# Carrier instructions after semaphore waits in all three phases, and the final layer norm's inverse square root moved to the vector engine

A Trainium2 kernel in raw Bass, reviewed for correctness before it was run.

## The reference

~~~python
import numpy as np
import jax
import jax.numpy as jnp
def _softmax(x, axis=-1):
    return jax.nn.softmax(x, axis=axis)
def _gelu(x):
    return jax.nn.gelu(x, approximate=True)
def _silu(x):
    return jax.nn.silu(x)
def _sigmoid(x):
    return jax.nn.sigmoid(x)
def _layernorm(x, axis=-1, eps=1e-05):
    m = jnp.mean(x, axis=axis, keepdims=True)
    v = jnp.var(x, axis=axis, keepdims=True)
    return (x - m) / jnp.sqrt(v + eps)
def _scatter_add(tgt, idx, src, axis=0):
    return tgt.at[idx].add(src)
def _segment_sum(src, seg, n):
    return jax.ops.segment_sum(src, seg, n)
kernel_name = 'mk_xattn_ffn_d1_seqx_r4_12dc73'
def setup_inputs(seed: int=0):
    np.random.seed(seed)
    _w = jnp.asarray
    def _rec_inputs():
        import jax
        import jax.numpy as jnp
        _rk = jax.random.key(seed)
        x = 7.22e-05 + 1 * jax.random.normal(jax.random.fold_in(_rk, 1), (32, 128, 256), jnp.float32)
        _lenS = 128 - jax.random.randint(jax.random.fold_in(_rk, 7), (32,), 0, max(1, 128 // 4) + 1, jnp.int32)
        _lenS2 = 128 - jax.random.randint(jax.random.fold_in(_rk, 8), (32,), 0, max(1, 128 // 4) + 1, jnp.int32)
        _ctx_768P = jax.random.normal(jax.random.fold_in(_rk, 11), (32, 16, 192), jnp.float32)
        _ctx_768c = jax.random.dirichlet(jax.random.fold_in(_rk, 511), 0.3 * jnp.ones((16,), jnp.float32), (32, 128))
        _ctx_768t = jnp.einsum('bsk,bkd->bsd', _ctx_768c, _ctx_768P)
        _ctx_768t = _ctx_768t * jax.lax.rsqrt(jnp.mean(jnp.square(_ctx_768t)) + 1e-12) * 0.953939
        ctx_768 = 2.09791e-05 + 1.00001 * (_ctx_768t + 0.3 * jax.random.normal(jax.random.fold_in(_rk, 611), (32, 128, 192), jnp.float32))
        return (x, ctx_768)
    x, ctx_768 = _rec_inputs()
    def _L0_xattn_setup():
        import jax, jax.numpy as jnp
        import numpy as np
        HEADS = 16
        DIM_HEAD = 64
        key = jax.random.key(seed)
        ks = jax.random.split(key, 7)
        B, Nq, Dq = (4, 512, 256)
        Nk, Dc = (256, 192)
        inner = HEADS * DIM_HEAD
        sq = 1.0 / np.sqrt(Dq)
        sc = 1.0 / np.sqrt(Dc)
        si = 1.0 / np.sqrt(inner)
        return {'x': jax.random.normal(ks[0], (B, Nq, Dq), dtype=jnp.float32), 'context': jax.random.normal(ks[1], (B, Nk, Dc), dtype=jnp.float32), 'Wq': jax.random.normal(ks[2], (Dq, inner), dtype=jnp.float32) * sq, 'Wk': jax.random.normal(ks[3], (Dc, inner), dtype=jnp.float32) * sc, 'Wv': jax.random.normal(ks[4], (Dc, inner), dtype=jnp.float32) * sc, 'Wo': jax.random.normal(ks[5], (inner, Dq), dtype=jnp.float32) * si, 'bo': jax.random.normal(ks[6], (Dq,), dtype=jnp.float32) * 0.01}
    _L0_xattn_all = _L0_xattn_setup()
    _L0_xattn_in = {k: v for k, v in _L0_xattn_all.items() if k in ('Wq', 'Wk', 'Wv', 'Wo', 'bo')}
    del _L0_xattn_all
    def _L0_ffn_setup():
        import jax, jax.numpy as jnp
        import numpy as np
        D = 256
        H = 1024
        E = 8
        B = 2
        T = 512
        LN_EPS = 1e-05
        def _layer_norm(r, gamma, beta):
            mu = jnp.mean(r, axis=-1, keepdims=True)
            var = jnp.mean(jnp.square(r - mu), axis=-1, keepdims=True)
            return (r - mu) * jax.lax.rsqrt(var + LN_EPS) * gamma + beta
        key = jax.random.key(seed)
        ks = jax.random.split(key, 9)
        s_in = 1.0 / np.sqrt(D)
        s_hid = 1.0 / np.sqrt(H)
        x = jax.random.normal(ks[0], (B, T, D), dtype=jnp.float32)
        Wg = jax.random.uniform(ks[1], (D, E), jnp.float32, -s_in, s_in)
        bg = jax.random.uniform(ks[2], (E,), jnp.float32, -s_in, s_in)
        W1 = jax.random.uniform(ks[3], (E, D, H), jnp.float32, -s_in, s_in)
        b1 = jax.random.uniform(ks[4], (E, H), jnp.float32, -s_in, s_in)
        W2 = jax.random.uniform(ks[5], (E, H, D), jnp.float32, -s_hid, s_hid)
        b2 = jax.random.uniform(ks[6], (E, D), jnp.float32, -s_hid, s_hid)
        gamma = jnp.ones((D,), jnp.float32)
        beta = jnp.zeros((D,), jnp.float32)
        return {'x': x, 'Wg': Wg, 'bg': bg, 'W1': W1, 'b1': b1, 'W2': W2, 'b2': b2, 'gamma': gamma, 'beta': beta}
    _L0_ffn_all = _L0_ffn_setup()
    _L0_ffn_in = {k: v for k, v in _L0_ffn_all.items() if k in ('Wg', 'bg', 'W1', 'b1', 'W2', 'b2', 'gamma', 'beta')}
    del _L0_ffn_all
    return {'x': x, 'ctx_768': ctx_768, 'L0_xattn_Wq': _L0_xattn_in['Wq'], 'L0_xattn_Wk': _L0_xattn_in['Wk'], 'L0_xattn_Wv': _L0_xattn_in['Wv'], 'L0_xattn_Wo': _L0_xattn_in['Wo'], 'L0_xattn_bo': _L0_xattn_in['bo'], 'L0_ffn_Wg': _L0_ffn_in['Wg'], 'L0_ffn_bg': _L0_ffn_in['bg'], 'L0_ffn_W1': _L0_ffn_in['W1'], 'L0_ffn_b1': _L0_ffn_in['b1'], 'L0_ffn_W2': _L0_ffn_in['W2'], 'L0_ffn_b2': _L0_ffn_in['b2'], 'L0_ffn_gamma': _L0_ffn_in['gamma'], 'L0_ffn_beta': _L0_ffn_in['beta']}
def reference(x, ctx_768, L0_xattn_Wq, L0_xattn_Wk, L0_xattn_Wv, L0_xattn_Wo, L0_xattn_bo, L0_ffn_Wg, L0_ffn_bg, L0_ffn_W1, L0_ffn_b1, L0_ffn_W2, L0_ffn_b2, L0_ffn_gamma, L0_ffn_beta):
    import jax
    import jax.numpy as jnp
    def _L0_xattn_ref(x, context, Wq, Wk, Wv, Wo, bo):
        import jax, jax.numpy as jnp
        import numpy as np
        HEADS = 16
        DIM_HEAD = 64
        B, Nq, _ = x.shape
        Nk = context.shape[1]
        h, dh = (HEADS, DIM_HEAD)
        q = (x @ Wq).reshape(B, Nq, h, dh)
        k = (context @ Wk).reshape(B, Nk, h, dh)
        v = (context @ Wv).reshape(B, Nk, h, dh)
        scale = 1.0 / jnp.sqrt(jnp.asarray(dh, dtype=x.dtype))
        scores = jnp.einsum('bqhd,bkhd->bhqk', q, k) * scale
        attn = jax.nn.softmax(scores, axis=-1)
        out = jnp.einsum('bhqk,bkhd->bqhd', attn, v).reshape(B, Nq, h * dh)
        return out @ Wo + bo
    def _L0_ffn_ref(x, Wg, bg, W1, b1, W2, b2, gamma, beta):
        import jax, jax.numpy as jnp
        import numpy as np
        D = 256
        H = 1024
        E = 8
        B = 2
        T = 512
        LN_EPS = 1e-05
        def _layer_norm(r, gamma, beta):
            mu = jnp.mean(r, axis=-1, keepdims=True)
            var = jnp.mean(jnp.square(r - mu), axis=-1, keepdims=True)
            return (r - mu) * jax.lax.rsqrt(var + LN_EPS) * gamma + beta
        logits = jnp.einsum('btd,de->bte', x, Wg) + bg
        top2_vals, top2_idx = jax.lax.top_k(logits, 2)
        scores = jax.nn.softmax(top2_vals, axis=-1)
        onehot = jax.nn.one_hot(top2_idx, E, dtype=x.dtype)
        combine = jnp.einsum('btk,btke->bte', scores, onehot)
        h = jnp.einsum('btd,edh->bteh', x, W1) + b1[None, None]
        h = jax.nn.gelu(h, approximate=False)
        y = jnp.einsum('bteh,ehd->bted', h, W2) + b2[None, None]
        out = jnp.einsum('bted,bte->btd', y, combine)
        return _layer_norm(x + out, gamma, beta)
    x = x + _L0_xattn_ref(_layernorm(x, axis=-1), ctx_768, L0_xattn_Wq, L0_xattn_Wk, L0_xattn_Wv, L0_xattn_Wo, L0_xattn_bo)
    x = x + _L0_ffn_ref(_layernorm(x, axis=-1), L0_ffn_Wg, L0_ffn_bg, L0_ffn_W1, L0_ffn_b1, L0_ffn_W2, L0_ffn_b2, L0_ffn_gamma, L0_ffn_beta)
    return x
_drawn_inputs = setup_inputs
def setup_inputs(seed=0):
    import zlib
    import numpy as np
    out = dict(_drawn_inputs(seed))
    spreads = {'L0_ffn_gamma': (1.0, 0.2), 'L0_ffn_beta': (0.0, 0.1)}
    factors = {'L0_xattn_bo': 5.381, 'L0_ffn_bg': 4.153, 'L0_ffn_b1': 8.0, 'L0_ffn_b2': 8.0}
    for name, (base, spread) in spreads.items():
        noise = np.random.default_rng([zlib.crc32(name.encode()), seed]).standard_normal(out[name].shape)
        drawn = base * np.exp(spread * noise) if base else spread * noise
        out[name] = jnp.asarray(drawn.astype(out[name].dtype))
    for name, factor in factors.items():
        out[name] = (out[name] * factor).astype(out[name].dtype)
    return out
~~~

## The kernel before

This version passed the check below.

Parts that the change does not touch are left out, as marked.

~~~python
from contextlib import ExitStack
import concourse.bass as bass
from concourse import mybir
F32 = mybir.dt.float32
F32R = mybir.dt.float32r
BF16 = mybir.dt.bfloat16
I32 = mybir.dt.int32
U32 = mybir.dt.uint32
ALU = mybir.AluOpType
ACT = mybir.ActivationFunctionType
AX_X = mybir.AxisListType.X
P = 128
B, D, DC = 32, 256, 192
HEADS, DH = 16, 64
INNER = HEADS * DH
GB = 4
GT = GB * P
NG = B // GB
NM = INNER // P
KD = D // P
E, H = 8, 1024
KH = H // P
REGION = B * P + P
SLOTS = (2 * B * P + E * (P - 1)) // P + 1
RING = 2
WIDE = KD * H
TILE_BITS = 7
assert KD * H == KH * D and 1 << TILE_BITS == P
EPS = 1e-5
RSQRT_SEED = 0x5F3759DF
def pair_bank_order(gate):
    order = ["c0", "c1"] + [f"v{j}" for j in range(2 * GB)] + ["x0", "x1", "q0", "k0", "q1", "k1"]
    for m in range(NM):
        if m >= 2:
            order.append(f"o{m - 2}")
        if 1 <= m < NM - 1:
            order += [f"q{m + 1}", f"k{m + 1}"]
        if gate:
            order += ROUTING_STEPS.get(m, [])
    return order + [f"o{NM - 2}", f"o{NM - 1}"]
ROUTING_STEPS = {0: ["z0", "z1"], 2: ["logits"], 4: ["rank"]}
FIRST, LATER, LAST = pair_bank_order(False), pair_bank_order(True), ["z0", "z1", "logits", "rank"]
# ... lines 43 to 51 left out
def is_first(g):
    return isinstance(g, int) and g == 0
def build(nc, x, ctx_in, Wq, Wk, Wv, Wo, bo, Wg, bg, W1, b1, W2, b2, gamma, beta, out):
    x2_dram = nc.dram_tensor("x2_dram", (B * P, D), F32).ap()
    z_dram = nc.dram_tensor("z_dram", (B * P, D), F32).ap()
    routed_in = nc.dram_tensor("routed_in", (E * REGION + P, D), F32).ap()
    routed_out = nc.dram_tensor("routed_out", (SLOTS * P, D), F32).ap()
    with ExitStack() as whole:
        def keep(name, shape, dt):
            return whole.enter_context(nc.sbuf_tensor(name, shape, dt))
        ident = keep("ident", [P, P], F32)
        places_all = keep("places_all", [P, NG, GB, 2], U32)
        weights_all = keep("weights_all", [P, NG, GB, 2], F32)
        chosen_sum = keep("chosen_sum", [P, E], BF16)
        ones_b = keep("ones_b", [P, P], BF16)
        attention(nc, x, ctx_in, Wq, Wk, Wv, Wo, bo, Wg, bg, x2_dram, z_dram, routed_in,
                  ident, places_all, weights_all, chosen_sum, ones_b)
        experts(nc, W1, b1, W2, b2, routed_in, routed_out, ident, places_all, chosen_sum, ones_b)
        combine(nc, x2_dram, z_dram, routed_out, gamma, beta, places_all, weights_all, out)
class Links:
    def __init__(self, eng, sem, before=0):
        self.eng, self.sem, self.before, self.n = eng, sem, before, 0
    def __call__(self, ins):
        self.n += 1
        ins.then_inc(self.sem, 1)
        self.eng.wait_ge(self.sem, self.before + self.n)
def rsqrt_and_shift(nc, link, mv, t, rstd, shift):
    v, a = t[:, 0:GB], t[:, GB:2 * GB]
    link(nc.vector.tensor_scalar(v, mv[:, :, 1], EPS, None, ALU.add))
    link(nc.vector.tensor_scalar(a.bitcast(I32), v.bitcast(I32), 1, None, ALU.logical_shift_right))
    link(nc.vector.tensor_scalar(rstd.bitcast(I32), a.bitcast(I32), -1.0, float(RSQRT_SEED),
                                 ALU.mult, ALU.add))
    for _ in range(3):
        link(nc.vector.scalar_tensor_tensor(out=a, in0=rstd, scalar=-0.5, in1=rstd,
                                            op0=ALU.mult, op1=ALU.mult))
        link(nc.vector.tensor_tensor(a, a, v, ALU.mult))
        link(nc.vector.scalar_tensor_tensor(out=rstd, in0=a, scalar=1.5, in1=rstd,
                                            op0=ALU.add, op1=ALU.mult))
    return nc.vector.scalar_tensor_tensor(out=shift, in0=mv[:, :, 0], scalar=-1.0, in1=rstd,
                                          op0=ALU.mult, op1=ALU.mult)
def attention(nc, x, ctx_in, Wq, Wk, Wv, Wo, bo, Wg, bg, x2_dram, z_dram, routed_in,
              ident, places_all, weights_all, chosen_sum, ones_b):
    with ExitStack() as ctx:
        def sb(name, shape, dt=F32):
            return ctx.enter_context(nc.sbuf_tensor(name, shape, dt))
        def psum(name, shape):
            return ctx.enter_context(nc.psum_tensor(name, shape, F32))
        def sem(name):
            return ctx.enter_context(nc.semaphore(name))
# ... lines 101 to 159 left out
        block = ctx.enter_context(nc.Block())
        def take(eng, name, g):
            b, n = pair_bank(name, g)
            if not (isinstance(n, int) and n == 0):
                eng.wait_ge(free[b], n)
            return b
        def filled(eng, name, g):
            b, n = pair_bank(name, g)
            eng.wait_ge(full[b], n + 1)
            return b
        def drained(eng, name, g, taken=None):
            b, n = pair_bank(name, g)
            if b != taken:
                eng.wait_ge(free[b], n + 1)
        @block.sync
        def _(sp):
# ... lines 176 to 183 left out
            with sp.Fori(1, NG) as g:
# ... lines 185 to 189 left out
                sp.wait_ge(x2_ready, GB * g)
                sp.dma_start(x2_dram[bass.ds(row, GT), :].rearrange("(b p) d -> p b d", p=P), x2[:, :, :]).then_inc(x2_stored, 16)
                sp.wait_ge(z_ready, g)
                sp.dma_start(z_dram[bass.ds(row, GT), :].rearrange("(b p) d -> p b d", p=P), z[:, :, :]).then_inc(z_stored, 16)
            sp.wait_ge(x2_ready, GB * NG)
            last = (NG - 1) * GT
            sp.dma_start(x2_dram[last:last + GT, :].rearrange("(b p) d -> p b d", p=P), x2[:, :, :]).then_inc(x2_stored, 16)
            sp.wait_ge(z_ready, NG)
            sp.dma_start(z_dram[last:last + GT, :].rearrange("(b p) d -> p b d", p=P), z[:, :, :]).then_inc(z_stored, 16)
            sp.wait_ge(x2_stored, 16 * NG)
            sp.wait_ge(z_stored, 16 * NG)
        @block.gpsimd
        def _(pool):
            pool.memset(ident[:, :], 0.0).then_inc(const_step, 1)
            pool.memset(before[:, :], 1.0).then_inc(const_step, 1)
            pool.memset(ones_b[:, :], 1.0).then_inc(const_ready, 1)
            pool.iota(expert_no[:, :], [[1, E]], base=0, channel_multiplier=0,
                      allow_small_or_imprecise_dtypes=True).then_inc(const_ready, 1)
            pool.iota(region_at[:, :], [[REGION, E]], base=0, channel_multiplier=0,
                      allow_small_or_imprecise_dtypes=True).then_inc(const_ready, 1)
            pool.memset(chosen_sum[:, :], 0.0).then_inc(const_ready, 1)
            pool.wait_ge(const_step, 2)
            pool.affine_select(out=ident[:, :], in_=ident[:, :], compare_op=ALU.not_equal, fill=1.0,
                               base=0, pattern=[[-1, P]], channel_multiplier=1).then_inc(const_ready, 1)
            pool.affine_select(out=before[:, :], in_=before[:, :], compare_op=ALU.is_gt, fill=0.0,
                               base=0, pattern=[[1, P]], channel_multiplier=-1).then_inc(const_ready, 1)
            pool.wait_ge(small_in, 16 * 3)
            def group(g):
                pool.wait_ge(norm1_ready, g + 1)
                if not is_first(g):
                    pool.wait_ge(xT_hi_ready, g * 2)
                    pool.wait_ge(x2_ready, GB * g)
                pool.wait_ge(const_ready, 6)
                for b in range(GB):
                    last = pool.tensor_scalar(xn[:, b, :], xin[:, b, :], rstd1[:, b:b + 1], shift1[:, b:b + 1], ALU.mult, ALU.add)
                last.then_inc(xn_ready, 1)
                pool.tensor_tensor(x_bo[:, :, :], xin[:, :, :], bo_all[:, :].unsqueeze(1).to_broadcast([P, GB, D]),
                                   ALU.add).then_inc(x_used, 1)
            def normalise_out(g):
                pool.wait_ge(norm2_ready, g)
                if not (isinstance(g, int) and g == 1):
                    pool.wait_ge(z_stored, 16 * g - 16)
                    pool.wait_ge(scattered, (16 * 2 * GB) * g - 16 * 2 * GB)
                pool.wait_ge(const_ready, 6)
                for b in range(GB):
                    last = pool.tensor_scalar(z[:, b, :], x2[:, b, :], rstd2[:, b:b + 1], shift2[:, b:b + 1], ALU.mult, ALU.add)
                last.then_inc(z_ready, 1)
            def scatter(g, picks):
                pool.wait_ge(places_ready, g)
                pool.wait_ge(z_ready, 1)
                for b, k in picks:
                    pool.indirect_dma_start(
                        out=routed_in, out_offset=bass.IndirectOffsetOnAxis(ap=places[:, b, k:k + 1], axis=0),
                        in_=z[:, b, :], in_offset=None).then_inc(scattered, 16)
            def steps(g):
                for m in range(NM):
                    for a in range(2):
                        pool.wait_ge(rec_ready, g * (2 * NM) + 2 * m + a + 1)
                        pool.tensor_tensor(probs[:, m % 2, a, :, :], probs[:, m % 2, a, :, :],
                                           row_rec[:, a, :].unsqueeze(2).to_broadcast([P, GB, P]), ALU.mult).then_inc(p_ready, 1)
                    if m >= NM - GB and not is_first(g):
                        scatter(g, [(m - (NM - GB), k) for k in range(2)])
# ... lines 252 to 346 left out
        def _(dve):
# ... lines 348 to 356 left out
                nc.vector.tensor_tensor(wo_lo[:, :, :].rearrange("p k n -> p (k n)"), stage[:, 1, :],
                                        wo_hi[:, :, :].rearrange("p k n -> p (k n)").bitcast(F32), ALU.subtract).then_inc(w_ready, 1)
            def statistics(link, src):
                for b in range(GB):
                    i = nc.vector.bn_stats(stats[:, b, :], src[:, b, :])
                link(i)
                for b in range(GB):
                    i = nc.vector.bn_aggr(mv[:, b, :], stats[:, b, :])
                link(i)
            def norm1(g, link):
                dve.wait_ge(x_in, g * 16 + 16)
                if not is_first(g):
                    dve.wait_ge(x_used, g)
                statistics(link, xin)
                rsqrt_and_shift(nc, link, mv, tmp, rstd1[:, :], shift1[:, :]).then_inc(norm1_ready, 1)
            def norm2(g, link):
                dve.wait_ge(x2_ready, GB * g)
                if not (isinstance(g, int) and g == 1):
                    dve.wait_ge(z_ready, g - 1)
                statistics(link, x2)
                rsqrt_and_shift(nc, link, mv, tmp, rstd2[:, :], shift2[:, :]).then_inc(norm2_ready, 1)
            def outputs_lo(g, m):
                b = pair_bank(f"o{m}", g)[0]
# ... lines 380 to 382 left out
            def group(g, link):
# ... lines 384 to 402 left out
                for m in range(NM):
# ... lines 404 to 413 left out
                    for a in range(2):
# ... lines 415 to 417 left out
                        link(nc.vector.tensor_reduce(row_sum[:, a, :], probs[:, m % 2, a, :, :], AX_X, ALU.add))
                        nc.vector.reciprocal(row_rec[:, a, :], row_sum[:, a, :]).then_inc(rec_ready, 1)
                    if gate:
                        routing(g, m, link)
# ... lines 422 to 426 left out
                for b in range(GB):
                    dve.wait_ge(y_full, GB * g + b + 1)
                    nc.vector.tensor_tensor(x2[:, b, :], y_ps[:, b, 0:D], x_bo[:, b, :], ALU.add).then_inc(x2_ready, 1)
            def routing(g, m, link):
                if m == 2:
                    b = filled(dve, "logits", g)
                    i = nc.vector.tensor_tensor(logits[:, :, :], pair[:, b, 0:GB * E].rearrange("p (t e) -> p t e", e=E),
                                                bg_all[:, :].unsqueeze(1).to_broadcast([P, GB, E]), ALU.add)
                    i.then_inc(free[b], 1)
                    drained(dve, "logits", g)
                    for t in range(GB):
                        i = nc.vector.max(best[:, t, :], logits[:, t, :])
                    link(i)
                    nc.vector.tensor_tensor(gap[:, :], best[:, :, 1], best[:, :, 0], ALU.subtract).then_inc(gap_ready, 1)
                    for t in range(GB):
                        i = nc.vector.max_index(best_at[:, t, :], best[:, t, :], logits[:, t, :])
                    link(i)
                    link(nc.vector.tensor_copy(best_f[:, :, :], best_at[:, :, 0:2]))
                    link(nc.vector.tensor_tensor(picks[:, :, :, :], expert_no[:, :].unsqueeze(1).unsqueeze(1).to_broadcast([P, GB, 2, E]),
                                                 best_f[:, :, :].unsqueeze(3).to_broadcast([P, GB, 2, E]), ALU.is_equal))
                    link(nc.vector.tensor_tensor(chosen[:, :, :], picks[:, :, 0, :], picks[:, :, 1, :], ALU.add))
                    link(nc.vector.tensor_copy(sums[:, 0, :], chosen_sum[:, :]))
                    for t in range(1, GB):
                        link(nc.vector.tensor_tensor(sums[:, t, :], sums[:, t - 1, :], chosen[:, t - 1, :], ALU.add))
                    i = nc.vector.tensor_tensor(chosen_sum[:, :], sums[:, GB - 1, :], chosen[:, GB - 1, :], ALU.add)
                    i.then_inc(chosen_ready, 1)
                if m == 4:
# ... lines 454 to 463 left out
                    i = nc.vector.tensor_copy(places[:, :, :], place_f[:, :, :])
                    i.then_inc(places_ready, 1)
                    nc.vector.tensor_copy(places_all[:, bass.ds(g - 1, 1), :, :].rearrange("p g t k -> p (g t) k"), place_f[:, :, :])
                    dve.wait_ge(odds_ready, g)
# ... lines 468 to 483 left out
        def _(pe):
# ... lines 485 to 601 left out
            def routing(g, m):
                if m == 0:
                    pe.wait_ge(z_ready, g)
                    for k in range(KD):
                        b = take(pe, f"z{k}", g)
# ... lines 607 to 617 left out
                if m == 4:
                    pe.wait_ge(chosen_ready, g)
                    b = take(pe, "rank", g)
                    for t in range(GB):
                        mm(pair[:, b, t * E:t * E + E], before[:, :], chosen[:, t, :], start=True, stop=False)
                        i = mm(pair[:, b, t * E:t * E + E], ones_b[:, :], sums[:, t, :], start=False, stop=True)
                    i.then_inc(full[b], 1)
            pe.wait_ge(const_ready, 6)
            pe.wait_ge(small_in, 48)
            group(0)
            with pe.Fori(1, NG) as g:
                group(g)
            routing(NG, 0)
            routing(NG, 2)
            routing(NG, 4)
LINKS_PER_GROUP = 75
def experts(nc, W1, b1, W2, b2, routed_in, routed_out, ident, places_all, chosen_sum, ones_b):
    with ExitStack() as ctx:
        def sb(name, shape, dt=F32):
            return ctx.enter_context(nc.sbuf_tensor(name, shape, dt))
        def psum(name, shape):
            return ctx.enter_context(nc.psum_tensor(name, shape, F32))
        def sem(name):
            return ctx.enter_context(nc.semaphore(name))
# ... lines 642 to 680 left out
        block = ctx.enter_context(nc.Block())
        def from_table(eng, table, s, top):
            return eng.value_load(table[0:1, bass.ds(s, 1)], min_val=0, max_val=top)
        @block.sync
        def _(sp):
            sp.dma_start(w1_first[:, :].rearrange("p (k h) -> p k h", k=KD), W1[0].rearrange("(k p) h -> p k h", p=P)).then_inc(first_in[0], 16)
            sp.dma_start(w2_first[:, :].rearrange("p (k d) -> p k d", k=KH), W2[0].rearrange("(k p) d -> p k d", p=P)).then_inc(first_in[1], 16)
            sp.wait_ge(zeros_ready, 1)
            sp.dma_start(routed_in[E * REGION:E * REGION + P, :], zeros[:, :]).then_inc(padded, 16)
            sp.wait_ge(pads_ready, 1)
            with sp.Fori(0, E) as e:
                row = from_table(sp, pad_row, e, E * REGION - P)
                sp.dma_start(routed_in[bass.ds(row, P), :], zeros[:, :]).then_inc(padded, 16)
            sp.wait_ge(slots_ready, 1)
            sp.wait_ge(padded, 16 * (E + 1))
            for s in range(2):
                row = from_table(sp, x_row, s, E * REGION)
                sp.dma_start(tile[:, s, :], routed_in[bass.ds(row, P), :]).then_inc(tile_in[s], 16)
            def load(s, j):
                row = from_table(sp, x_row, sp.snap(s + 2), E * REGION)
                sp.wait_ge(rt_full, s + 1)
                sp.dma_start(tile[:, j, :], routed_in[bass.ds(row, P), :]).then_inc(tile_in[j], 16)
            def store(s, j):
                row = s * P if isinstance(s, int) else sp.snap(s * P)
                sp.wait_ge(y_ready, s + 1)
                sp.dma_start(routed_out[bass.ds(row, P), :], y[:, j, :]).then_inc(y_stored[j], 16)
            load(0, 0)
            load(1, 1)
# ... lines 709 to 713 left out
            for s in range(SLOTS - 4, SLOTS):
                store(s, s % 2)
            sp.wait_ge(y_stored[0], 16 * (SLOTS // 2))
            sp.wait_ge(y_stored[1], 16 * (SLOTS // 2))
        @block.gpsimd
        def _(pool):
            def load_weights(e):
                one = bass.ds(e, 1)
                pool.dma_start(w1_stage[:, :].rearrange("p (k h) -> p k h", k=KD), W1[one, :, :].rearrange("a (k p) h -> p (a k) h", p=P)).then_inc(w1_in, 16)
                pool.dma_start(w2_stage[:, :].rearrange("p (k d) -> p k d", k=KH), W2[one, :, :].rearrange("a (k p) d -> p (a k) d", p=P)).then_inc(w2_in, 16)
            def load_biases(e, r):
                one = bass.ds(e, 1)
                pool.dma_start(b1_all[:, r * H:r * H + H], b1[one, :].to_broadcast([P, H])).then_inc(b_in, 16)
                pool.dma_start(b2_all[:, r * D:r * D + D], b2[one, :].to_broadcast([P, D])).then_inc(b_in, 16)
            load_weights(1)
            pool.memset(zeros[:, :], 0.0).then_inc(zeros_ready, 1)
# ... lines 730 to 735 left out
            load_biases(1, 1)
            def split(e, r):
                at = slice(r * WIDE, r * WIDE + WIDE)
                for n, (hi, lo, stage, came, ready) in enumerate(((w1_hi, w1_lo, w1_stage, w1_in, w1_ready),
                                                                  (w2_hi, w2_lo, w2_stage, w2_in, w2_ready))):
                    pool.wait_ge(came, 16 * e)
                    pool.tensor_scalar(hi[:, at], stage[:, :], 1.0, 0.0, ALU.mult, ALU.add).then_inc(w_hi_done, 1)
                    pool.wait_ge(b_in, 32 * e + 32)
                    pool.wait_ge(w_hi_done, 2 * e - 1 + n)
                    pool.tensor_tensor(lo[:, at], stage[:, :], hi[:, at].bitcast(F32), ALU.subtract).then_inc(ready, 1)
            def weights(e, r, more):
                done = from_table(pool, end_slot, pool.snap(e - RING) if not isinstance(e, int) else e - RING, SLOTS)
                pool.wait_ge(y_ready, done)
                load_biases(e, r)
                split(e, r)
                if more:
                    after(e)
            def after(e):
                pool.wait_ge(w1_ready, e)
                pool.wait_ge(w2_ready, e)
# ... lines 756 to 765 left out
        def _(act):
            for n, (hi, stage) in enumerate(((w1_hi, w1_first), (w2_hi, w2_first))):
                act.wait_ge(first_in[n], 16)
                nc.scalar.activation(hi[:, 0:WIDE], stage[:, :], ACT.Identity).then_inc(first_hi, 1)
            def high_inputs(s):
                act.wait_ge(rt_full, s + 1)
                nc.scalar.activation(rT_hi[:, :, :], rt_ps[:, 0:KD, :], ACT.Identity).then_inc(rT_hi_ready, 1)
            def high_hidden(s):
                for a in range(2):
                    act.wait_ge(ht_full, 2 * s + a + 1)
                    nc.scalar.activation(hT_hi[:, 4 * a:4 * a + 4, :], ht_ps[:, a, :, :], ACT.Identity).then_inc(hT_hi_ready, 1)
            def gelu(s):
                for a in range(2):
                    act.wait_ge(h_biased, 2 * s + a + 1)
                    nc.scalar.activation(hid[:, 512 * a:512 * a + 512], hid[:, 512 * a:512 * a + 512], ACT.Gelu).then_inc(h_ready, 1)
            high_inputs(0)
            with act.Fori(0, SLOTS - 1) as s:
                gelu(s)
                high_inputs(act.snap(s + 1))
                high_hidden(s)
            gelu(SLOTS - 1)
            high_hidden(SLOTS - 1)
        @block.vector
        def _(dve):
            link = Links(dve, chain)
            dve.wait_ge(counted, 1)
            link(nc.vector.tensor_copy(counts[:, :], n_ps[:, 0:E]))
            dve.wait_ge(no_ready, 2)
            nc.vector.tensor_tensor(pad_row[:, :], counts[:, :], regions[:, :], ALU.add).then_inc(pads_ready, 1)
            link(nc.vector.tensor_scalar(tiles_i[:, :], counts[:, :], float(P - 1), None, ALU.add))
            link(nc.vector.tensor_scalar(tiles_i[:, :], tiles_i[:, :], TILE_BITS, None, ALU.logical_shift_right))
# ... lines 797 to 815 left out
            nc.vector.tensor_scalar(b1_at[:, :], half[:, :], float(H), None, ALU.mult)
            nc.vector.tensor_scalar(b2_at[:, :], half[:, :], float(D), None, ALU.mult).then_inc(slots_ready, 1)
            for n, (lo, hi, stage) in enumerate(((w1_lo, w1_hi, w1_first), (w2_lo, w2_hi, w2_first))):
                dve.wait_ge(first_hi, n + 1)
# ... lines 820 to 830 left out
            def bias_hidden(s):
                at = from_table(dve, b1_at, s, (RING - 1) * H)
                ats = [dve.snap(at + 512 * a) for a in range(2)]
                for a in range(2):
                    dve.wait_ge(h_full, 2 * s + a + 1)
                    nc.vector.tensor_tensor(hid[:, 512 * a:512 * a + 512], h_ps[:, a, :], b1_all[:, bass.ds(ats[a], 512)], ALU.add).then_inc(h_biased, 1)
            def outputs(s, j):
                at = from_table(dve, b2_at, s, (RING - 1) * D)
                if not (isinstance(s, int) and s < 2):
                    dve.wait_ge(y_stored[j], (s // 2) * 16 if isinstance(s, int) else s * 8 - 8 * j)
                dve.wait_ge(yo_full, s + 1)
                nc.vector.tensor_tensor(y[:, j, :], yo_ps[:, 0:D], b2_all[:, bass.ds(at, D)], ALU.add).then_inc(y_ready, 1)
            def step(s, j, more=True):
                bias_hidden(s)
# ... lines 845 to 874 left out
        def _(pe):
            mm, tr = nc.tensor.matmul, nc.tensor.transpose
            mm(n_ps[:, 0:E], ones_b[:, :], chosen_sum[:, :], start=True, stop=True).then_inc(counted, 1)
            def three(out, a_hi, a_lo, b_hi, b_lo, start, stop):
                mm(out, a_hi, b_hi, start=start, stop=False)
# ... lines 880 to 928 left out
            step(0, 0)
            with pe.Fori(0, SLOTS // 2 - 1) as i:
                step(pe.snap(i * 2 + 1), 1)
                step(pe.snap(i * 2 + 2), 0)
            step(SLOTS - 1, 1)
            outputs(SLOTS - 1)
def combine(nc, x2_dram, z_dram, routed_out, gamma, beta, places_all, weights_all, out):
    with ExitStack() as ctx:
        def sb(name, shape, dt=F32):
            return ctx.enter_context(nc.sbuf_tensor(name, shape, dt))
        def sem(name):
            return ctx.enter_context(nc.semaphore(name))
        gamma_all, beta_all = sb("gamma_all", [P, D]), sb("beta_all", [P, D])
        eps, nothing = sb("eps", [P, 1]), sb("nothing", [P, 1])
        rows = sb("rows", [P, 2, GB, 2], U32)
        y = sb("y_rows", [P, 2, GB, 2, D])
        z, x2 = sb("z_rows", [P, 2, GB, D]), sb("x2_rows", [P, 2, GB, D])
        r = sb("r", [P, 2, GB, D])
        normed, result = sb("normed", [P, 2, GB, D]), sb("result", [P, 2, GB, D])
        stats, mv = sb("stats2", [P, GB, 6]), sb("mv2", [P, GB, 2])
        std = sb("std", [P, GB])
        rstd, shift = sb("rstd", [P, 2, GB]), sb("shift", [P, 2, GB])
        params_in, consts_ready, chain = sem("params_in"), sem("consts_ready"), sem("combine_chain")
        z_in, x2_in, y_in = [sem("z0_in"), sem("z1_in")], [sem("x20_in"), sem("x21_in")], [sem("y0_in"), sem("y1_in")]
        rows_ready, summed, mv_ready, std_ready = sem("rows_ready"), sem("summed"), sem("mv_ready"), sem("std_ready")
        norm_ready, normed_ready, result_ready = sem("norm_ready"), sem("normed_ready"), sem("result_ready")
        x2_beta_ready = sem("x2_beta_ready")
        out_stored = [sem("out0_stored"), sem("out1_stored")]
        block = ctx.enter_context(nc.Block())
        @block.sync
        def _(sp):
            sp.dma_start(gamma_all[:, :], gamma.rearrange("(a n) -> a n", a=1).to_broadcast([P, D])).then_inc(params_in, 16)
            sp.dma_start(beta_all[:, :], beta.rearrange("(a n) -> a n", a=1).to_broadcast([P, D])).then_inc(params_in, 16)
            def load(g, j):
                row = g * GT if isinstance(g, int) else sp.snap(g * GT)
                if not isinstance(g, int):
                    sp.wait_ge(result_ready, g - 1)
                sp.dma_start(z[:, j, :, :], z_dram[bass.ds(row, GT), :].rearrange("(b p) d -> p b d", p=P)).then_inc(z_in[j], 16)
                sp.dma_start(x2[:, j, :, :], x2_dram[bass.ds(row, GT), :].rearrange("(b p) d -> p b d", p=P)).then_inc(x2_in[j], 16)
            def store(g, j):
                at = g * GB if isinstance(g, int) else sp.snap(g * GB)
# ... lines 970 to 983 left out
        @block.gpsimd
        def _(pool):
            def gather(g, j):
                pool.wait_ge(rows_ready, g + 1)
                if not isinstance(g, int):
                    pool.wait_ge(summed, g - 1)
                pool.wait_ge(consts_ready, 2)
                for b in range(GB):
                    for k in range(2):
                        pool.indirect_dma_start(
                            out=y[:, j, b, k, :], out_offset=None, in_=routed_out,
                            in_offset=bass.IndirectOffsetOnAxis(ap=rows[:, j, b, k:k + 1], axis=0)).then_inc(y_in[j], 16)
            def add_beta(g, j):
                pool.wait_ge(params_in, 32)
                pool.wait_ge(x2_in[j], (g // 2 + 1) * 16 if isinstance(g, int) else g * 8 + (16 - 8 * j))
                pool.tensor_tensor(x2[:, j, :, :], x2[:, j, :, :], beta_all[:, :].unsqueeze(1).to_broadcast([P, GB, D]), ALU.add).then_inc(x2_beta_ready, 1)
            pool.memset(eps[:, :], EPS).then_inc(consts_ready, 1)
            pool.memset(nothing[:, :], 0.0).then_inc(consts_ready, 1)
            gather(0, 0)
            gather(1, 1)
            with pool.Fori(1, NG // 2) as i:
                gather(pool.snap(i * 2), 0)
                add_beta(pool.snap(i * 2 - 2), 0)
                gather(pool.snap(i * 2 + 1), 1)
                add_beta(pool.snap(i * 2 - 1), 1)
            add_beta(NG - 2, 0)
            add_beta(NG - 1, 1)
        @block.scalar
        def _(act):
            act.wait_ge(consts_ready, 2)
            def group(g, j):
                act.wait_ge(mv_ready, g + 1)
                nc.scalar.activation(std[:, :], mv[:, :, 1], ACT.Sqrt, bias=eps[:, :]).then_inc(std_ready, 1)
                act.wait_ge(norm_ready, g + 1)
                if not (isinstance(g, int) and g < 2):
                    act.wait_ge(result_ready, g - 1)
                for b in range(GB):
                    i = nc.scalar.activation(normed[:, j, b, :], r[:, j, b, :], ACT.Identity, scale=rstd[:, j, b:b + 1], bias=shift[:, j, b:b + 1])
                i.then_inc(normed_ready, 1)
            group(0, 0)
            group(1, 1)
            with act.Fori(1, NG // 2) as i:
                group(act.snap(i * 2), 0)
                group(act.snap(i * 2 + 1), 1)
        @block.vector
        def _(dve):
            def take_rows(g, j):
                at = g if isinstance(g, int) else dve.snap(g)
                nc.vector.tensor_copy(rows[:, j, :, :], places_all[:, bass.ds(at, 1), :, :].rearrange("p g t k -> p (g t) k")).then_inc(rows_ready, 1)
            def add_up(g, j, link):
                fixed = isinstance(g, int)
                if not (fixed and g < 2):
                    dve.wait_ge(normed_ready, g - 1)
                dve.wait_ge(z_in[j], (g // 2 + 1) * 16 if fixed else g * 8 + (16 - 8 * j))
                dve.wait_ge(y_in[j], (g // 2 + 1) * (32 * GB) if fixed else g * (16 * GB) + (32 - 16 * j) * GB)
                dve.wait_ge(rows_ready, 2)
                for k in range(2):
                    for b in range(GB):
                        w = weights_all[:, bass.ds(g, 1), b:b + 1, k:k + 1].rearrange("p g t k -> p (g t k)")
                        i = nc.vector.scalar_tensor_tensor(out=r[:, j, b, :], in0=y[:, j, b, k, :], scalar=w,
                                                           in1=(z if k == 0 else r)[:, j, b, :], op0=ALU.mult, op1=ALU.add)
                    link(i)
                for b in range(GB):
                    i = nc.vector.bn_stats(stats[:, b, :], r[:, j, b, :])
                i.then_inc(summed, 1)
                dve.wait_ge(summed, g + 1)
                dve.wait_ge(rows_ready, 2)
                for b in range(GB):
                    i = nc.vector.bn_aggr(mv[:, b, :], stats[:, b, :])
                i.then_inc(mv_ready, 1)
            def scale(g, j, link):
                dve.wait_ge(std_ready, g + 1)
                link(nc.vector.reciprocal(rstd[:, j, :], std[:, :]))
                nc.vector.scalar_tensor_tensor(out=shift[:, j, :], in0=mv[:, :, 0], scalar=-1.0, in1=rstd[:, j, :],
                                               op0=ALU.mult, op1=ALU.mult).then_inc(norm_ready, 1)
            def finish(g, j, link):
                if not (isinstance(g, int) and g < 2):
                    dve.wait_ge(out_stored[j], g * 8 - 8 * j)
                dve.wait_ge(x2_beta_ready, g + 1)
                dve.wait_ge(normed_ready, g + 1)
                link(nc.vector.tensor_tensor(normed[:, j, :, :], normed[:, j, :, :], gamma_all[:, :].unsqueeze(1).to_broadcast([P, GB, D]), ALU.mult))
                nc.vector.tensor_tensor(result[:, j, :, :], normed[:, j, :, :], x2[:, j, :, :], ALU.add).then_inc(result_ready, 1)
            def step(g, j, link, ahead=True):
                add_up(g, j, link)
# ... lines 1068 to 1073 left out
            take_rows(1, 1)
            dve.wait_ge(params_in, 32)
            link = Links(dve, chain)
            step(0, 0, link)
            step(1, 1, link)
            step(2, 0, link)
            with dve.Fori(1, NG // 2 - 2) as i:
                link = Links(dve, chain, i * (2 * STEP_LINKS) + (STEP_LINKS - 1))
                step(dve.snap(i * 2 + 1), 1, link)
                step(dve.snap(i * 2 + 2), 0, link)
                assert link.n == 2 * STEP_LINKS
            link = Links(dve, chain, (NG - 3) * STEP_LINKS - 1)
            step(NG - 3, 1, link)
            step(NG - 2, 0, link, False)
            step(NG - 1, 1, link, False)
            finish(NG - 1, 1, link)
STEP_LINKS = 4
_INS = ["x", "ctx_768", "L0_xattn_Wq", "L0_xattn_Wk", "L0_xattn_Wv", "L0_xattn_Wo", "L0_xattn_bo", "L0_ffn_Wg",
        "L0_ffn_bg", "L0_ffn_W1", "L0_ffn_b1", "L0_ffn_W2", "L0_ffn_b2", "L0_ffn_gamma", "L0_ffn_beta"]
def kernel(**inputs):
    import numpy as _np
    import concourse.bacc as _bacc
    from concourse.bass_utils import run_bass_kernel_spmd as _run
    nc = _bacc.Bacc("TRN2", target_bir_lowering=False, num_devices=1)
    arrays, args = {}, []
    for name in _INS:
        a = _np.ascontiguousarray(inputs[name])
        arrays[f"in_{name}"] = a
        args.append(nc.dram_tensor(f"in_{name}", a.shape, mybir.dt.from_np(a.dtype), kind="ExternalInput").ap())
    args.append(nc.dram_tensor("out_0", (B, P, D), F32, kind="ExternalOutput").ap())
# ... lines 1104 to 1107 left out
~~~

## The change

The change adds a small persistent SBUF tensor, `cells`, and a one-element `carry` add that takes a semaphore wait ahead of a run of instructions. It replaces the repeated waits on constants that stood in those places. In `combine`, the ScalarE square root and its handshake give way to the Newton `rsqrt_and_shift` already used in attention, so the statistics stay on VectorE. The first trip of the ScalarE expert loop is peeled, and the constant and link counts are updated to match.

~~~diff
--- before.py
+++ after.py
@@ -26,8 +26,9 @@
 WIDE = KD * H
 TILE_BITS = 7
 assert KD * H == KH * D and 1 << TILE_BITS == P
 EPS = 1e-5
+CELLS = 16
 RSQRT_SEED = 0x5F3759DF
 def pair_bank_order(gate):
     order = ["c0", "c1"] + [f"v{j}" for j in range(2 * GB)] + ["x0", "x1", "q0", "k0", "q1", "k1"]
     for m in range(NM):
@@ -60,15 +61,18 @@
         def keep(name, shape, dt):
             return whole.enter_context(nc.sbuf_tensor(name, shape, dt))
         ident = keep("ident", [P, P], F32)
         places_all = keep("places_all", [P, NG, GB, 2], U32)
+        cells = keep("cells", [P, CELLS, 2], F32)
         weights_all = keep("weights_all", [P, NG, GB, 2], F32)
         chosen_sum = keep("chosen_sum", [P, E], BF16)
         ones_b = keep("ones_b", [P, P], BF16)
         attention(nc, x, ctx_in, Wq, Wk, Wv, Wo, bo, Wg, bg, x2_dram, z_dram, routed_in,
-                  ident, places_all, weights_all, chosen_sum, ones_b)
-        experts(nc, W1, b1, W2, b2, routed_in, routed_out, ident, places_all, chosen_sum, ones_b)
-        combine(nc, x2_dram, z_dram, routed_out, gamma, beta, places_all, weights_all, out)
+                  ident, places_all, weights_all, chosen_sum, ones_b, cells)
+        experts(nc, W1, b1, W2, b2, routed_in, routed_out, ident, places_all, chosen_sum, ones_b, cells)
+        combine(nc, x2_dram, z_dram, routed_out, gamma, beta, places_all, weights_all, cells, out)
+def carry(eng, cell):
+    return eng.tensor_tensor(cell[:, 0:1], cell[:, 1:2], cell[:, 1:2], ALU.add)
 class Links:
     def __init__(self, eng, sem, before=0):
         self.eng, self.sem, self.before, self.n = eng, sem, before, 0
     def __call__(self, ins):
@@ -89,9 +93,9 @@
                                             op0=ALU.add, op1=ALU.mult))
     return nc.vector.scalar_tensor_tensor(out=shift, in0=mv[:, :, 0], scalar=-1.0, in1=rstd,
                                           op0=ALU.mult, op1=ALU.mult)
 def attention(nc, x, ctx_in, Wq, Wk, Wv, Wo, bo, Wg, bg, x2_dram, z_dram, routed_in,
-              ident, places_all, weights_all, chosen_sum, ones_b):
+              ident, places_all, weights_all, chosen_sum, ones_b, cells):
     with ExitStack() as ctx:
         def sb(name, shape, dt=F32):
             return ctx.enter_context(nc.sbuf_tensor(name, shape, dt))
         def psum(name, shape):
@@ -201,8 +205,9 @@
         @block.gpsimd
         def _(pool):
             pool.memset(ident[:, :], 0.0).then_inc(const_step, 1)
             pool.memset(before[:, :], 1.0).then_inc(const_step, 1)
+            pool.memset(cells[:, :, :], 0.0).then_inc(const_ready, 1)
             pool.memset(ones_b[:, :], 1.0).then_inc(const_ready, 1)
             pool.iota(expert_no[:, :], [[1, E]], base=0, channel_multiplier=0,
                       allow_small_or_imprecise_dtypes=True).then_inc(const_ready, 1)
             pool.iota(region_at[:, :], [[REGION, E]], base=0, channel_multiplier=0,
@@ -213,14 +218,15 @@
                                base=0, pattern=[[-1, P]], channel_multiplier=1).then_inc(const_ready, 1)
             pool.affine_select(out=before[:, :], in_=before[:, :], compare_op=ALU.is_gt, fill=0.0,
                                base=0, pattern=[[1, P]], channel_multiplier=-1).then_inc(const_ready, 1)
             pool.wait_ge(small_in, 16 * 3)
+            pool.wait_ge(const_ready, 7)
             def group(g):
                 pool.wait_ge(norm1_ready, g + 1)
                 if not is_first(g):
                     pool.wait_ge(xT_hi_ready, g * 2)
                     pool.wait_ge(x2_ready, GB * g)
-                pool.wait_ge(const_ready, 6)
+                    carry(pool, cells[:, 0, :])
                 for b in range(GB):
                     last = pool.tensor_scalar(xn[:, b, :], xin[:, b, :], rstd1[:, b:b + 1], shift1[:, b:b + 1], ALU.mult, ALU.add)
                 last.then_inc(xn_ready, 1)
                 pool.tensor_tensor(x_bo[:, :, :], xin[:, :, :], bo_all[:, :].unsqueeze(1).to_broadcast([P, GB, D]),
@@ -229,15 +235,16 @@
                 pool.wait_ge(norm2_ready, g)
                 if not (isinstance(g, int) and g == 1):
                     pool.wait_ge(z_stored, 16 * g - 16)
                     pool.wait_ge(scattered, (16 * 2 * GB) * g - 16 * 2 * GB)
-                pool.wait_ge(const_ready, 6)
+                    carry(pool, cells[:, 1, :])
                 for b in range(GB):
                     last = pool.tensor_scalar(z[:, b, :], x2[:, b, :], rstd2[:, b:b + 1], shift2[:, b:b + 1], ALU.mult, ALU.add)
                 last.then_inc(z_ready, 1)
             def scatter(g, picks):
-                pool.wait_ge(places_ready, g)
-                pool.wait_ge(z_ready, 1)
+                if picks[0][0] == 0:
+                    pool.wait_ge(places_ready, g)
+                    carry(pool, cells[:, 2, :])
                 for b, k in picks:
                     pool.indirect_dma_start(
                         out=routed_in, out_offset=bass.IndirectOffsetOnAxis(ap=places[:, b, k:k + 1], axis=0),
                         in_=z[:, b, :], in_offset=None).then_inc(scattered, 16)
@@ -359,8 +366,9 @@
             def statistics(link, src):
                 for b in range(GB):
                     i = nc.vector.bn_stats(stats[:, b, :], src[:, b, :])
                 link(i)
+                carry(nc.vector, cells[:, 3, :])
                 for b in range(GB):
                     i = nc.vector.bn_aggr(mv[:, b, :], stats[:, b, :])
                 link(i)
             def norm1(g, link):
@@ -433,8 +441,9 @@
                     i = nc.vector.tensor_tensor(logits[:, :, :], pair[:, b, 0:GB * E].rearrange("p (t e) -> p t e", e=E),
                                                 bg_all[:, :].unsqueeze(1).to_broadcast([P, GB, E]), ALU.add)
                     i.then_inc(free[b], 1)
                     drained(dve, "logits", g)
+                    carry(nc.vector, cells[:, 4, :])
                     for t in range(GB):
                         i = nc.vector.max(best[:, t, :], logits[:, t, :])
                     link(i)
                     nc.vector.tensor_tensor(gap[:, :], best[:, :, 1], best[:, :, 0], ALU.subtract).then_inc(gap_ready, 1)
@@ -621,18 +630,18 @@
                     for t in range(GB):
                         mm(pair[:, b, t * E:t * E + E], before[:, :], chosen[:, t, :], start=True, stop=False)
                         i = mm(pair[:, b, t * E:t * E + E], ones_b[:, :], sums[:, t, :], start=False, stop=True)
                     i.then_inc(full[b], 1)
-            pe.wait_ge(const_ready, 6)
+            pe.wait_ge(const_ready, 7)
             pe.wait_ge(small_in, 48)
             group(0)
             with pe.Fori(1, NG) as g:
                 group(g)
             routing(NG, 0)
             routing(NG, 2)
             routing(NG, 4)
 LINKS_PER_GROUP = 75
-def experts(nc, W1, b1, W2, b2, routed_in, routed_out, ident, places_all, chosen_sum, ones_b):
+def experts(nc, W1, b1, W2, b2, routed_in, routed_out, ident, places_all, chosen_sum, ones_b, cells):
     with ExitStack() as ctx:
         def sb(name, shape, dt=F32):
             return ctx.enter_context(nc.sbuf_tensor(name, shape, dt))
         def psum(name, shape):
@@ -738,15 +747,17 @@
                 at = slice(r * WIDE, r * WIDE + WIDE)
                 for n, (hi, lo, stage, came, ready) in enumerate(((w1_hi, w1_lo, w1_stage, w1_in, w1_ready),
                                                                   (w2_hi, w2_lo, w2_stage, w2_in, w2_ready))):
                     pool.wait_ge(came, 16 * e)
+                    carry(pool, cells[:, 5 + n, :])
                     pool.tensor_scalar(hi[:, at], stage[:, :], 1.0, 0.0, ALU.mult, ALU.add).then_inc(w_hi_done, 1)
                     pool.wait_ge(b_in, 32 * e + 32)
                     pool.wait_ge(w_hi_done, 2 * e - 1 + n)
                     pool.tensor_tensor(lo[:, at], stage[:, :], hi[:, at].bitcast(F32), ALU.subtract).then_inc(ready, 1)
             def weights(e, r, more):
                 done = from_table(pool, end_slot, pool.snap(e - RING) if not isinstance(e, int) else e - RING, SLOTS)
                 pool.wait_ge(y_ready, done)
+                carry(pool, cells[:, 7, :])
                 load_biases(e, r)
                 split(e, r)
                 if more:
                     after(e)
@@ -778,9 +789,12 @@
                 for a in range(2):
                     act.wait_ge(h_biased, 2 * s + a + 1)
                     nc.scalar.activation(hid[:, 512 * a:512 * a + 512], hid[:, 512 * a:512 * a + 512], ACT.Gelu).then_inc(h_ready, 1)
             high_inputs(0)
-            with act.Fori(0, SLOTS - 1) as s:
+            gelu(0)
+            high_inputs(1)
+            high_hidden(0)
+            with act.Fori(1, SLOTS - 1) as s:
                 gelu(s)
                 high_inputs(act.snap(s + 1))
                 high_hidden(s)
             gelu(SLOTS - 1)
@@ -931,27 +945,26 @@
                 step(pe.snap(i * 2 + 1), 1)
                 step(pe.snap(i * 2 + 2), 0)
             step(SLOTS - 1, 1)
             outputs(SLOTS - 1)
-def combine(nc, x2_dram, z_dram, routed_out, gamma, beta, places_all, weights_all, out):
+def combine(nc, x2_dram, z_dram, routed_out, gamma, beta, places_all, weights_all, cells, out):
     with ExitStack() as ctx:
         def sb(name, shape, dt=F32):
             return ctx.enter_context(nc.sbuf_tensor(name, shape, dt))
         def sem(name):
             return ctx.enter_context(nc.semaphore(name))
         gamma_all, beta_all = sb("gamma_all", [P, D]), sb("beta_all", [P, D])
-        eps, nothing = sb("eps", [P, 1]), sb("nothing", [P, 1])
         rows = sb("rows", [P, 2, GB, 2], U32)
         y = sb("y_rows", [P, 2, GB, 2, D])
         z, x2 = sb("z_rows", [P, 2, GB, D]), sb("x2_rows", [P, 2, GB, D])
         r = sb("r", [P, 2, GB, D])
         normed, result = sb("normed", [P, 2, GB, D]), sb("result", [P, 2, GB, D])
         stats, mv = sb("stats2", [P, GB, 6]), sb("mv2", [P, GB, 2])
-        std = sb("std", [P, GB])
+        tmp = sb("tmp2", [P, 2 * GB])
         rstd, shift = sb("rstd", [P, 2, GB]), sb("shift", [P, 2, GB])
-        params_in, consts_ready, chain = sem("params_in"), sem("consts_ready"), sem("combine_chain")
+        params_in, chain = sem("params_in"), sem("combine_chain")
         z_in, x2_in, y_in = [sem("z0_in"), sem("z1_in")], [sem("x20_in"), sem("x21_in")], [sem("y0_in"), sem("y1_in")]
-        rows_ready, summed, mv_ready, std_ready = sem("rows_ready"), sem("summed"), sem("mv_ready"), sem("std_ready")
+        rows_ready, summed = sem("rows_ready"), sem("summed")
         norm_ready, normed_ready, result_ready = sem("norm_ready"), sem("normed_ready"), sem("result_ready")
         x2_beta_ready = sem("x2_beta_ready")
         out_stored = [sem("out0_stored"), sem("out1_stored")]
         block = ctx.enter_context(nc.Block())
@@ -986,9 +999,9 @@
             def gather(g, j):
                 pool.wait_ge(rows_ready, g + 1)
                 if not isinstance(g, int):
                     pool.wait_ge(summed, g - 1)
-                pool.wait_ge(consts_ready, 2)
+                carry(pool, cells[:, 8 + j, :])
                 for b in range(GB):
                     for k in range(2):
                         pool.indirect_dma_start(
                             out=y[:, j, b, k, :], out_offset=None, in_=routed_out,
@@ -996,10 +1009,8 @@
             def add_beta(g, j):
                 pool.wait_ge(params_in, 32)
                 pool.wait_ge(x2_in[j], (g // 2 + 1) * 16 if isinstance(g, int) else g * 8 + (16 - 8 * j))
                 pool.tensor_tensor(x2[:, j, :, :], x2[:, j, :, :], beta_all[:, :].unsqueeze(1).to_broadcast([P, GB, D]), ALU.add).then_inc(x2_beta_ready, 1)
-            pool.memset(eps[:, :], EPS).then_inc(consts_ready, 1)
-            pool.memset(nothing[:, :], 0.0).then_inc(consts_ready, 1)
             gather(0, 0)
             gather(1, 1)
             with pool.Fori(1, NG // 2) as i:
                 gather(pool.snap(i * 2), 0)
@@ -1009,12 +1020,9 @@
             add_beta(NG - 2, 0)
             add_beta(NG - 1, 1)
         @block.scalar
         def _(act):
-            act.wait_ge(consts_ready, 2)
             def group(g, j):
-                act.wait_ge(mv_ready, g + 1)
-                nc.scalar.activation(std[:, :], mv[:, :, 1], ACT.Sqrt, bias=eps[:, :]).then_inc(std_ready, 1)
                 act.wait_ge(norm_ready, g + 1)
                 if not (isinstance(g, int) and g < 2):
                     act.wait_ge(result_ready, g - 1)
                 for b in range(GB):
@@ -1035,9 +1043,8 @@
                 if not (fixed and g < 2):
                     dve.wait_ge(normed_ready, g - 1)
                 dve.wait_ge(z_in[j], (g // 2 + 1) * 16 if fixed else g * 8 + (16 - 8 * j))
                 dve.wait_ge(y_in[j], (g // 2 + 1) * (32 * GB) if fixed else g * (16 * GB) + (32 - 16 * j) * GB)
-                dve.wait_ge(rows_ready, 2)
                 for k in range(2):
                     for b in range(GB):
                         w = weights_all[:, bass.ds(g, 1), b:b + 1, k:k + 1].rearrange("p g t k -> p (g t k)")
                         i = nc.vector.scalar_tensor_tensor(out=r[:, j, b, :], in0=y[:, j, b, k, :], scalar=w,
@@ -1046,17 +1053,14 @@
                 for b in range(GB):
                     i = nc.vector.bn_stats(stats[:, b, :], r[:, j, b, :])
                 i.then_inc(summed, 1)
                 dve.wait_ge(summed, g + 1)
-                dve.wait_ge(rows_ready, 2)
+                carry(nc.vector, cells[:, 10, :])
                 for b in range(GB):
                     i = nc.vector.bn_aggr(mv[:, b, :], stats[:, b, :])
-                i.then_inc(mv_ready, 1)
+                link(i)
             def scale(g, j, link):
-                dve.wait_ge(std_ready, g + 1)
-                link(nc.vector.reciprocal(rstd[:, j, :], std[:, :]))
-                nc.vector.scalar_tensor_tensor(out=shift[:, j, :], in0=mv[:, :, 0], scalar=-1.0, in1=rstd[:, j, :],
-                                               op0=ALU.mult, op1=ALU.mult).then_inc(norm_ready, 1)
+                rsqrt_and_shift(nc, link, mv, tmp, rstd[:, j, :], shift[:, j, :]).then_inc(norm_ready, 1)
             def finish(g, j, link):
                 if not (isinstance(g, int) and g < 2):
                     dve.wait_ge(out_stored[j], g * 8 - 8 * j)
                 dve.wait_ge(x2_beta_ready, g + 1)
@@ -1086,9 +1090,9 @@
             step(NG - 3, 1, link)
             step(NG - 2, 0, link, False)
             step(NG - 1, 1, link, False)
             finish(NG - 1, 1, link)
-STEP_LINKS = 4
+STEP_LINKS = 16
 _INS = ["x", "ctx_768", "L0_xattn_Wq", "L0_xattn_Wk", "L0_xattn_Wv", "L0_xattn_Wo", "L0_xattn_bo", "L0_ffn_Wg",
         "L0_ffn_bg", "L0_ffn_W1", "L0_ffn_b1", "L0_ffn_W2", "L0_ffn_b2", "L0_ffn_gamma", "L0_ffn_beta"]
 def kernel(**inputs):
     import numpy as _np
~~~

## The check

The check is the build for the chip, then a run in the instruction-level simulator with its race detector on. The run must end, and the outputs must be finite and agree with the reference within bounds. The ways it can end:

A. it passes
B. a data race: two accesses to the same memory (SBUF, PSUM or DRAM) that nothing orders, a PSUM bank conflict among them
C. a semaphore race: a wait that different increments can meet, or an increment or clear that is not ordered with a wait and can change what the wait sees
D. deadlock or hang: instructions wait on each other for ever, whether the build finds the cycle, the simulator stops, or the run times out
E. NaN or inf turns up in an output or on the way
F. wrong values: finite, but they differ from the reference by more than the check allows
G. a read of memory that was never written or still holds another tile's data, or an access out of bounds
H. the build refuses the kernel: no space, an operand or instruction that the hardware rules do not allow, or a check of the builder such as low-precision accumulation
I. the chip stops the program with an error

## The review, before the run

**Initial value of `cells`.** The only writer of the input halves is `pool.memset(cells[:, :, :], 0.0).then_inc(const_ready, 1)`. Every `carry` reads `cell[:, 1:2]`.
- GpSimd is covered: `pool.wait_ge(const_ready, 7)` precedes all its carries.
- VectorE uses cells 3, 4 and 10. Cell 4 follows `filled(dve, "logits", g)`, which comes from TensorE after its own wait of 7. Cell 10 lies in a later block.
- Cell 3 is the doubtful one. `statistics` runs inside `norm1(0)`, whose only visible wait in group 0 is `dve.wait_ge(x_in, g * 16 + 16)`, a DMA count from the sync queue. `link(i)` orders VectorE only against itself.
- GpSimd's first product for group 0 waits on `norm1_ready`, so it comes after this carry and cannot order it.
- Before the change, VectorE reached the constants only in routing, behind TensorE. No `const_ready` wait for VectorE is added. A hidden wait of 6 would presumably have become 7, as the TensorE one did.

Unless omitted code makes VectorE drain a TensorE bank such as `c0` before `norm1(0)`, the memset write and the carry read are unordered. The memset probably finishes long before x arrives, so the value read would be 0. A detector that works from ordering would still report the pair.

**`const_ready` counts.** The increments are cells, ones_b, expert_no, region_at, chosen_sum and two affine selects, which is 7. GpSimd and TensorE wait for 7. All come from one engine in order.

**Rewrites of output cells.** Cells 0, 1, 2, 5, 6 and 7 are followed by GpSimd instructions whose increments come back before the next carry. Cells 3, 4 and 10 are followed by links. Cells 8 and 9 in `gather` have weaker chains, because only DMAs follow at first. They are same-engine writes to the same bytes in order, so the risk is small.

**Removed waits.**
- `z_ready, 1` in `scatter` is implied by `places_ready`, through logits and the TensorE wait on `z_ready, g`.
- Waiting for `places_ready` only when `picks[0][0] == 0` is enough for later picks in the same program order.
- `rows_ready, 2` guarded nothing that `add_up` reads.
- `consts_ready` loses both of its tensors and all its waiters together.

**Carry before DMAs.** `load_biases`, `scatter` and `gather` now follow a wait that may sit on the carry. This needs the wait to hold back later GpSimd DMAs. Waits are taken in program order here, so this looks safe.

**Links in `combine`.** One step has 2 in the sums, 1 for `bn_aggr`, 3 + 9 in `rsqrt_and_shift` and 1 in `finish`, which is 16. Three steps without one `finish` give 47. The loop base at i = 1 is 32 + 15 = 47. The tail base is (8 − 3)·16 − 1 = 79, also right. The assertion of 32 per trip holds.

**Buffers in `combine`.** `mv` and `tmp2` are touched by VectorE only, with links between uses. `rstd[:, j]` and `shift[:, j]` are rewritten after `normed_ready >= g - 1`, which covers ScalarE's read two groups back. ScalarE's wait on `norm_ready` also covers `r`.

**Numerics.** The variance plus EPS, the seed and three Newton steps match the routine that already passes in attention. The bitcast is between 4-byte types.

**ScalarE peel.** `SLOTS` is 72. Slot 0 runs outside the loop, 1 to 70 inside and 71 after. The order and counts are unchanged.

**Space and operands.** `cells` takes 128 bytes per partition. Both inputs of `carry` are the same partition-0 column, so the Trainium skill's VectorE quadrant hazard does not arise.

The place that deserves the least trust is `carry(nc.vector, cells[:, 3, :])` on its first execution.

Chances: A 0.37, B 0.50, C 0.02, D 0.03, E 0.01, F 0.02, G 0.03, H 0.02, I 0.00.

Forecast: B

## The result

The version failed with a data race.

~~~text
RaceCondition: Single-core race (core 0)
WRITE(cells) without proper synchronization with prior op WRITE(cells) which is Pool instruction #382, but this WRITE is only synchronized with Pool instructions through #381.
Prior Instruction I-4716 :  PL TensorTensor wait:S[rows_ready]>=1 out=[dt.float32@cells_set+16:[[32, 128], [1, 1]]] in=[dt.float32@cells_set+17:[[32, 128], [1, 1]], dt.float32@cells_set+17:[[32, 128], [1, 1]]] op=AluOpType.add 
Current Instruction I-4780 :  PL TensorTensor wait:S[summed]>=R[Pool_tmp_4777] out=[dt.float32@cells_set+16:[[32, 128], [1, 1]]] in=[dt.float32@cells_set+17:[[32, 128], [1, 1]], dt.float32@cells_set+17:[[32, 128], [1, 1]]] op=AluOpType.add 
~~~

## The repair

A later version passed the same check. Against the failing version:

~~~diff
--- before.py
+++ after.py
@@ -994,19 +994,19 @@
             store(NG - 1, 1)
             sp.wait_ge(out_stored[0], 16 * (NG // 2))
             sp.wait_ge(out_stored[1], 16 * (NG // 2))
         @block.gpsimd
         def _(pool):
             def gather(g, j):
                 pool.wait_ge(rows_ready, g + 1)
                 if not isinstance(g, int):
                     pool.wait_ge(summed, g - 1)
-                carry(pool, cells[:, 8 + j, :])
+                    carry(pool, cells[:, 8 + j, :])
                 for b in range(GB):
                     for k in range(2):
                         pool.indirect_dma_start(
                             out=y[:, j, b, k, :], out_offset=None, in_=routed_out,
                             in_offset=bass.IndirectOffsetOnAxis(ap=rows[:, j, b, k:k + 1], axis=0)).then_inc(y_in[j], 16)
             def add_beta(g, j):
                 pool.wait_ge(params_in, 32)
                 pool.wait_ge(x2_in[j], (g // 2 + 1) * 16 if isinstance(g, int) else g * 8 + (16 - 8 * j))
                 pool.tensor_tensor(x2[:, j, :, :], x2[:, j, :, :], beta_all[:, :].unsqueeze(1).to_broadcast([P, GB, D]), ALU.add).then_inc(x2_beta_ready, 1)
~~~

## Why

The race is between two executions of one line in `gather`: `carry(pool, cells[:, 8 + j, :])`. The failing version runs it for every group. `carry` writes `cell[:, 0:1]` and carries no `then_inc`.

**Which two instructions.** Each cell holds 2 floats, so `cells_set+16` is the output half of cell 8, which is `j = 0`. The prior instruction waits `S[rows_ready]>=1`, a constant. That is `gather(0, 0)`, where `g + 1` is 1. The current one waits `S[summed]` against a register, which GpSimd does only inside `with pool.Fori(1, NG // 2) as i:`. The prior write named is still the one before the loop, not the loop instruction itself. So this is the first trip, `i = 1`, and the call is `gather(2, 0)`.

**What the second write waits for.** `gather(2, 0)` waits for `rows_ready >= 3` and `summed >= 1`. Both are posted by VectorE. `summed` reaches 1 after `add_up(0)`. That step waits for the loads of z and for `y_in[0]`, which the eight gather DMAs of `gather(0, 0)` raise to 8 × 16 = 128.

Those DMAs stand after the carry in GpSimd's program. Their completion says that the DMAs landed, not that the GpSimd add before them completed. The tool gives them no such credit: the second write is "only synchronized with Pool instructions through #381", and the carry is #382.

Between the two cell-8 writes GpSimd issues only eight DMAs, the cell-9 carry and eight more DMAs. None of these is a GpSimd compute instruction with an increment. The first such instruction, the add in `add_beta(0)`, comes after `gather(2, 0)`. The message shows that the detector did not take program order on GpSimd as order for this pair. Cell 9 has the same shape between `gather(1, 1)` and `gather(3, 1)`, except that `add_beta(0)` now lies between. Its increment would help only if one of the waits before `gather(3, 1)`'s carry (such as `rows_ready >= 4` or `summed >= 2`) led back to it, and whether that pair would also be reported was not run.

**Why the repair works.** Indenting the line under `if not isinstance(g, int):` removes the carry from `gather(0, 0)` and `gather(1, 1)`. The first writes of cells 8 and 9 in this phase are then in trip 1, and only trip-to-trip pairs remain. These have a real chain:

- Trip `i` writes cell 8 for `g = 2i`, then runs `add_beta(2i - 2)`, whose add raises `x2_beta_ready` to `2i - 1`. That later GpSimd increment covers the carry.
- VectorE's `finish(2i - 2)` waits for `x2_beta_ready >= 2i - 1`.
- That `finish` precedes `add_up(2i)`, which raises `summed` to `2i + 1`.
- Trip `i + 1` has `g = 2i + 2` and waits for `summed >= 2i + 1`.

For cell 9 the same steps use `add_beta(2i - 1)`, the value `2i`, `finish(2i - 1)` and `add_up(2i + 1)`. The body of `step` after `add_up` is partly left out. That `finish` lags one step follows from the link base of `3 * 16 - 1 = 47` at `i = 1` and from the last call `finish(NG - 1, 1, link)`.

The repair cures the reported pair by deleting its first member. It is the only line changed. The peeled ScalarE loop, the link count of 16, the `const_ready` count of 7 and the move to `rsqrt_and_shift` stand unchanged in the passing version, so none of them is the cause.

The evidence does not show which instruction #381 is, nor which wait gave that much.

## On a chip

Nothing shown suggests harm on a chip: both writes store 0.0 + 0.0, and no line shown reads `cell[:, 0:1]`. Each GpSimd core also works on its own partitions, and the Trainium skill's page on TensorE ("TensorE: Matmul & The Clock Gate") calls its queue strict FIFO per core, so both writes of a partition come from one core in order. This rests on that page, the skill's GPSIMD page for the partitions of each core, and the code; no chip run is shown.

## The review in hindsight

The letter was right, but the place was not. The review trusted least the first `carry(nc.vector, cells[:, 3, :])`. The passing version keeps that carry and the memset it reads from, so that pair is not a race under this check; lines that may order it are left out.

The real fault was in view and was dismissed: "Cells 8 and 9 in `gather` have weaker chains, because only DMAs follow at first. They are same-engine writes to the same bytes in order, so the risk is small." The step assumed, without checking, that program order on GpSimd satisfies the detector.

The code argued otherwise. The kernel puts semaphores between dependent operations of one engine in many places, as `Links` does for VectorE and `w_hi_done` does for GpSimd. Working out `summed >= 1` for `gather(2, 0)` back through `add_up(0)` would have reached DMA increments and VectorE's own, but no GpSimd compute increment after the carry, with `add_beta(0)` still ahead.

## What to carry to other kernels

When a GpSimd or VectorE instruction without an increment writes a fixed scratch location repeatedly, treat each pair of successive writes as needing a semaphore chain or an explicit drain, even on one engine. Follow the second write's wait back until it reaches a compute increment of that engine at or after the first write. Here a DMA issued after the write and waited on did not supply that chain for the detector. Check the trips before a loop and the first trip apart from the steady state, since the instruction that closes the chain may not have run yet.
